# A change to a kernel

A Trainium2 kernel in Tile for eight cores. Each change is traced through the code before it is run; then its result is given, and at the end why.

## The inputs

From the reference program:

~~~python
kernel_name = 'mk_prb_d2_jaxref_r8_787103'
~~~

The reference program's inputs, by name, type and shape, before any split over the cores:

~~~text
L0_attn_inputs: bfloat16 [16, 512, 128]
L0_attn_W_q: bfloat16 [16, 128, 8]
L0_attn_b_q: bfloat16 [16, 8]
L0_attn_W_k: bfloat16 [16, 128, 8]
L0_attn_b_k: bfloat16 [16, 8]
L0_attn_W_v: bfloat16 [16, 128, 8]
L0_attn_b_v: bfloat16 [16, 8]
L0_attn_W_o: bfloat16 [128, 128]
L0_attn_b_o: bfloat16 [128]
L0_ffn_wf: bfloat16 [128, 128]
L0_ffn_uf: bfloat16 [128, 128]
L0_ffn_bf: bfloat16 [128]
L0_ffn_wi: bfloat16 [128, 128]
L0_ffn_ui: bfloat16 [128, 128]
L0_ffn_bi: bfloat16 [128]
L0_ffn_wc: bfloat16 [128, 128]
L0_ffn_uc: bfloat16 [128, 128]
L0_ffn_bc: bfloat16 [128]
L0_ffn_wo: bfloat16 [128, 128]
L0_ffn_uo: bfloat16 [128, 128]
L0_ffn_bo: bfloat16 [128]
L0_ffn_in_c: bfloat16 [128]
L1_attn_in_proj_weight: bfloat16 [384, 128]
L1_attn_in_proj_bias: bfloat16 [384]
L1_attn_rel_k_table: bfloat16 [33, 8]
L1_attn_rel_v_table: bfloat16 [33, 8]
L1_attn_out_w: bfloat16 [128, 128]
L1_attn_out_b: bfloat16 [128]
L1_ffn_router_w: bfloat16 [8, 128]
L1_ffn_gate_w: bfloat16 [8, 352, 128]
L1_ffn_up_w: bfloat16 [8, 352, 128]
L1_ffn_down_w: bfloat16 [8, 128, 352]
~~~

## The kernel

This version passes the check below. Parts that the changes do not touch are left out, as marked.

~~~python
from concourse import mybir
import concourse.bass as bass
from concourse.kernels.custom_comms.mesh import tile_mesh_alltoall_device, tile_mesh_allgather_device
AF = mybir.ActivationFunctionType
ALU = mybir.AluOpType
AX = mybir.AxisListType
f32 = mybir.dt.float32
f32r = mybir.dt.float32r
bf16 = mybir.dt.bfloat16
i32 = mybir.dt.int32
G8 = [list(range(8))]
EPS = 1e-5
# ... lines 13 to 18 left out
    }
def kernel(tc, ins, outs):
    nc = tc.nc
    V, S, PE, PL = nc.vector, nc.scalar, nc.tensor, nc.gpsimd
    I = {k: v[tuple(slice(None) for _ in v.shape)] for k, v in ins.items()}
    out = outs[0][:, :, :]
    pid = nc.partition_id()
    with tc.sbuf_pool(name="per", bufs=1) as per:
        def T(shape, dt, name):
# ... lines 28 to 41 stand in the diff
        nc.sync.dma_start(out=wnat[:, 8], in_=I["L0_attn_W_o"])
        nc.sync.dma_start(out=wnat[:, 9:12], in_=I["L1_attn_in_proj_weight"].rearrange("(t f) e -> f t e", t=3))
        nc.sync.dma_start(out=wnat[:, 12], in_=I["L1_attn_out_w"])
        brow = T([1, 8, 128], bf16, "brow")
        for n, k in enumerate(("L0_attn_b_q", "L0_ffn_bf", "L0_ffn_bi", "L0_ffn_bc", "L0_ffn_bo", "L0_attn_b_o", "L1_attn_out_b")):
            a = I[k]
            a = a.rearrange("h e -> (h e)") if len(a.shape) == 2 else a
            nc.gpsimd.dma_start(out=brow[0:1, n], in_=a.unsqueeze(0))
        bcol = T([128, 8], bf16, "bcol")
        nc.gpsimd.dma_start(out=bcol[:, 0:1], in_=I["L0_ffn_in_c"].unsqueeze(1))
        nc.gpsimd.dma_start(out=bcol[:, 1:2], in_=I["L0_attn_b_v"].rearrange("h e -> (h e)").unsqueeze(1))
        nc.gpsimd.dma_start(out=bcol[:, 2:5], in_=I["L1_attn_in_proj_bias"].rearrange("(t f) -> f t", t=3))
        rtab = T([33, 2, 8], bf16, "rtab")
        nc.gpsimd.dma_start(out=rtab[:, 0], in_=I["L1_attn_rel_k_table"])
        nc.gpsimd.dma_start(out=rtab[:, 1], in_=I["L1_attn_rel_v_table"])
        rw = T([8, 128], bf16, "rw")
        nc.gpsimd.dma_start(out=rw[:], in_=I["L1_ffn_router_w"])
        gun = T([128, 2, 3, 128], bf16, "gun")
        for n, k in enumerate(("gate", "up")):
            src = I["L1_ffn_%s_w" % k][0]
            nc.sync.dma_start(out=gun[:, n, 0:2], in_=src[0:256].rearrange("(c p) h -> p c h", p=128))
            nc.sync.dma_start(out=gun[0:96, n, 2], in_=src[256:352])
        dwn = T([128, 352], bf16, "dwn")
        nc.sync.dma_start(out=dwn[:], in_=I["L1_ffn_down_w"][0])
        idf = T([128, 128], f32, "idf")
        PL.memset(idf[:], 0.0)
        PL.affine_select(out=idf[:], in_=idf[:], compare_op=ALU.not_equal, fill=1.0, base=0, pattern=[[-1, 128]], channel_multiplier=1)
        idb = T([128, 128], bf16, "idb")
# ... lines 70 to 157 stand in the diff
                PE.matmul(p[:].rearrange("p h e -> p (h e)"), lhsT=xbl[:, 128 * n:128 * n + 128], rhs=wv[:].rearrange("p h e -> p (h e)"), start=False, stop=True)
                S.copy(vt[:, n, :, 0:8], p[:])
                V.tensor_tensor(out=vt[:, n, :, 8:16], in0=p[:], in1=vt[:, n, :, 0:8].bitcast(f32), op=ALU.subtract)
            wT = T([128, 9, 128], bf16, "wT")
            uT = T([128, 4, 128], f32, "uT")
            p1 = big(bf16)
            for n in range(8):
                PE.transpose(p1[:, 128 * n:128 * n + 128], wnat[:, n], idb[:])
            p1 = p1[:].rearrange("p (a b) -> p a b", a=8)
            V.tensor_scalar(out=wT[:, 0:2], in0=p1[:, 0:2], scalar1=0.5, scalar2=None, op0=ALU.mult)
            V.tensor_copy(wT[:, 2], p1[:, 2])
            V.tensor_copy(wT[:, 3], p1[:, 6])
            V.tensor_scalar(out=uT[:, 0:2], in0=p1[:, 3:5], scalar1=0.25, scalar2=None, op0=ALU.mult)
            V.tensor_scalar(out=uT[:, 2], in0=p1[:, 5], scalar1=0.5, scalar2=None, op0=ALU.mult)
            V.tensor_scalar(out=uT[:, 3], in0=p1[:, 7], scalar1=0.5, scalar2=None, op0=ALU.mult)
# ... lines 173 to 178 left out
            V.tensor_copy(wT[:, 4:9].rearrange("p a b -> p (a b)"), p2[:, 0:640])
            wsend = T([128, 1088], bf16, "wsend")
            PL.memset(wsend[:], 0.0)
            p3 = big(bf16)
            for n in range(2):
                for c in range(3):
                    r = 128 if c < 2 else 96
                    PE.transpose(p3[:, 352 * n + 128 * c:352 * n + 128 * c + r], gun[0:r, n, c], idb[0:r, 0:r])
            V.tensor_copy(wsend[:, 0:704], p3[:, 0:704])
            p4 = mis((128, 384), bf16)
            for c in range(3):
                r = 128 if c < 2 else 96
                PE.transpose(p4[0:r, 128 * c:128 * c + 128], dwn[:, 128 * c:128 * c + r], idb[:])
            V.tensor_copy(wsend[:, 704:960], p4[:, 0:256])
            V.tensor_copy(wsend[0:96, 960:1088], p4[0:96, 256:384])
# ... lines 194 to 214 stand in the diff
                C = state["C"]
                for k in range(3):
                    PE.matmul(gp[:, k, 64 * u:64 * u + 64], lhsT=uT[:, k], rhs=C[:], start=False, stop=True, skip_group_check=True)
                tg = wk.tile([128, 3, 64], f32, name="tg", bufs=2)
                S.activation(tg[:], gp[:, :, 64 * u:64 * u + 64], AF.Tanh)
                bb = wk.tile([128, 64], f32, name="bb", bufs=2)
                aa = wk.tile([128, 64], f32, name="aa", bufs=2)
                V.scalar_tensor_tensor(out=bb[:], in0=tg[:, 1], scalar=1.0, in1=tg[:, 2], op0=ALU.add, op1=ALU.mult)
                V.scalar_tensor_tensor(out=aa[:], in0=tg[:, 0], scalar=1.0, in1=C[:], op0=ALU.add, op1=ALU.mult)
# ... lines 224 to 288 stand in the diff
                for n in range(4):
                    i = 4 * half + n
# ... lines 291 to 306 stand in the diff
            eP = T([16, 16, 8], bf16, "eP")
            PL.memset(eP[:], 1.0)
            PL.affine_select(out=eP[:], in_=eP[:], compare_op=ALU.is_equal, fill=0.0, base=0, pattern=[[-1, 16], [0, 8]], channel_multiplier=1)
            oE = T([8, 8, 128], bf16, "oE")
            PL.memset(oE[:], 1.0)
            PL.affine_select(out=oE[:], in_=oE[:], compare_op=ALU.is_equal, fill=0.0, base=0, pattern=[[-1, 8], [0, 128]], channel_multiplier=1)
            sel = T([128, 8, 8, 16], bf16, "sel")
            V.tensor_copy(sel[:], idb[:].rearrange("p (l t) -> p l t", l=8).unsqueeze(2).to_broadcast([128, 8, 8, 16]))
            ramp = T([128, 8], f32, "ramp")
            for e in range(8):
                V.memset(ramp[:, e:e + 1], float(8 - e))
            pr = mis((128, 64))
            rrep = T([33, 16, 8], bf16, "rrep")
            V.tensor_copy(rrep[:], rtab[:, 0].unsqueeze(1).to_broadcast([33, 16, 8]))
            irep = T([33, 16, 8, 16], bf16, "irep")
            for t in range(16):
                PL.tensor_copy(irep[:, t], idb[0:33, 16 - t:32 - t].unsqueeze(1).to_broadcast([33, 8, 16]))
            PE.matmul(pr[:, 0:33], lhsT=rrep[:].rearrange("p a b -> p (a b)"), rhs=idb[0:33, 0:33], start=True, stop=True)
            rkT = T([128, 33], bf16, "rkT")
            V.tensor_copy(rkT[:], pr[:, 0:33])
            RK = T([128, 16, 8, 16], bf16, "RK")
            for t in range(16):
                V.tensor_tensor(out=RK[:, t], in0=mKh[:], in1=rkT[:, 16 - t:32 - t].unsqueeze(1).to_broadcast([128, 8, 16]), op=ALU.mult)
            pr = mis((128, 16, 8))
            for t in range(16):
                PE.matmul(pr[:, t], lhsT=irep[:, t].rearrange("p a b -> p (a b)"), rhs=rtab[:, 1], start=t == 0, stop=True, skip_group_check=True)
            RV = T([128, 16, 8, 8], bf16, "RV")
            for t in range(16):
                V.tensor_tensor(out=RV[:, t], in0=mV[:], in1=pr[:, t].unsqueeze(1).to_broadcast([128, 8, 8]), op=ALU.mult)
            pr = mis((128, 8), bf16)
            PE.transpose(pr[:], rw[:], idb[0:8, 0:8])
# ... lines 338 to 394 stand in the diff
            mx = wk.tile([128, 8, 2, 8], bf16, name="mx")
            for n in range(8):
                p = ps.tile([128, 2, 8, 16], bf16, name="pt", tag="a", bufs=2)
                for f in range(2):
                    PE.transpose(p[:, f].rearrange("p a b -> p (a b)"), sb[:, f, 128 * n:128 * n + 128], idb[:])
                V.tensor_reduce(mx[:, n].rearrange("p a b -> p (a b)"), p[:].rearrange("p f a b -> p (f a) b"), axis=AX.X, op=ALU.max)
            p = ps.tile([16, 1024], bf16, name="pm", tag="a", bufs=2)
            for n in range(8):
                PE.transpose(p[:, 128 * n:128 * n + 128], mx[:, n].rearrange("p a b -> p (a b)"), idb[:])
            mT = wk.tile([16, 1024], bf16, name="mT")
            V.tensor_copy(mT[:], p[:])
            pT = wk.tile([128, 2, 64, 16], bf16, name="pT")
            for f in range(2):
                for sh in range(2):
                    PE.matmul(ST[:, f, 32 * sh:32 * sh + 32].rearrange("p s t -> p (s t)"), lhsT=eN[:, f].rearrange("p a b -> p (a b)"), rhs=mT[:, 512 * sh:512 * sh + 512], start=False, stop=True, skip_group_check=True)
                S.activation(pT[:, f], ST[:, f], AF.Exp, scale=rsq8)
            pl = ps.tile([128, 8, 2, 8], f32, name="pl", tag="a", bufs=2)
            for n in range(8):
                for f in range(2):
                    PE.matmul(pl[:, n, f], lhsT=pT[:, f].rearrange("p s t -> p (s t)")[:, 128 * n:128 * n + 128], rhs=mV[:, :, 0], start=n == 0 and f == 0, stop=True, skip_group_check=True)
            rl = wk.tile([128, 8, 16], f32, name="rl")
            V.reciprocal(rl[:], pl[:].rearrange("p n f h -> p n (f h)"))
            rlb = wk.tile([128, 8, 16], bf16, name="rlb")
            V.tensor_copy(rlb[:], rl[:])
            p = ps.tile([16, 1024], bf16, name="pm", tag="a", bufs=2)
            for n in range(8):
                PE.transpose(p[:, 128 * n:128 * n + 128], rlb[:, n], idb[:])
            rT2 = wk.tile([16, 1024], bf16, name="rT2")
            V.tensor_copy(rT2[:], p[:])
            for sh in range(2):
                po = ps.tile([128, 32, 16], f32, name="po", tag="o", bufs=2)
                for f in range(2):
                    r = slice(64 * f, 64 * f + 64)
# ... lines 428 to 439 stand in the diff
                c = slice(128 * n, 128 * n + 128)
                PE.matmul(pl[:, n], lhsT=xT[:, c], rhs=rT[:], start=n == 0, stop=False, skip_group_check=True)
                PE.matmul(pl[:, n], lhsT=xTl[:, c], rhs=rT[:], start=False, stop=True, skip_group_check=True)
            lm = wk.tile([128, 8], f32, name="lm")
            V.tensor_reduce(lm[:], pl[:], axis=AX.X, op=ALU.max)
            eq = wk.tile([128, 8, 8], f32, name="eq")
            V.tensor_tensor(out=eq[:], in0=pl[:], in1=lm[:].unsqueeze(2).to_broadcast([128, 8, 8]), op=ALU.is_equal)
            V.tensor_tensor(out=eq[:], in0=eq[:], in1=ramp[:].unsqueeze(1).to_broadcast([128, 8, 8]), op=ALU.mult)
            V.tensor_reduce(lm[:], eq[:], axis=AX.X, op=ALU.max)
            oh = wk.tile([128, 8, 8], bf16, name="oh")
            V.tensor_tensor(out=oh[:], in0=eq[:], in1=lm[:].unsqueeze(2).to_broadcast([128, 8, 8]), op=ALU.is_equal)
            p = ps.tile([8, 1024], bf16, name="pe", tag="g", bufs=2)
            for n in range(8):
                PE.transpose(p[:, 128 * n:128 * n + 128], oh[:, n], idb[:])
            ohT = wk.tile([8, 1024], bf16, name="ohT")
# ... lines 455 to 463 stand in the diff
                    c = slice(512 * half, 512 * half + 512)
                    p = ps.tile([128, 512], f32, name="pmk", tag="g", bufs=2)
                    PE.matmul(p[:], lhsT=oE[:, e], rhs=ohT[:, c], start=True, stop=True)
                    V.tensor_tensor(out=xe[:, c], in0=p[:], in1=xT[:, c], op=ALU.mult)
                for ch in range(3):
                    r = 128 if ch < 2 else 96
                    for half in range(2):
                        c = slice(512 * half, 512 * half + 512)
                        pg = ps.tile([128, 512], f32, name="pg", tag="g", bufs=2)
                        pu = ps.tile([128, 512], f32, name="pu", tag="u", bufs=2)
                        PE.matmul(pg[0:r], lhsT=wall[:, e, 128 * ch:128 * ch + r], rhs=xe[:, c], start=True, stop=True)
                        PE.matmul(pu[0:r], lhsT=wall[:, e, 352 + 128 * ch:352 + 128 * ch + r], rhs=xe[:, c], start=True, stop=True)
                        sg = wk.tile([128, 512], bf16, name="sg", bufs=3)
                        S.activation(sg[0:r], pg[0:r], AF.Silu)
                        hh = wk.tile([128, 512], bf16, name="hh", bufs=3)
                        V.tensor_tensor(out=hh[0:r], in0=pu[0:r], in1=sg[0:r], op=ALU.mult)
                        for n in range(4):
                            i = 4 * half + n
                            PE.matmul(acc[:, i], lhsT=hh[0:r, 128 * n:128 * n + 128], rhs=wall[0:r, e, 704 + 128 * ch:832 + 128 * ch], start=False, stop=e == 7 and ch == 2, skip_group_check=True)
            fin = T([128, 8, 128], bf16, "fin")
            for half in range(2):
# ... lines 485 to 491 stand in the diff
~~~

## The check

Each version is built for the chip and then run in the instruction-level simulator with its race detector on. The run must end, and the outputs must be finite and agree with the reference within bounds. A version can fail by a data race, a semaphore race, a deadlock, NaN or inf, wrong values, a read of memory that it has not written, or a refusal by the build. The simulator fills memory that was never written with NaN and refuses most reads of bytes that still belong to an earlier tile. Tile gives a tile its slot at its first write; tiles of one tag take their slots in the order in which the code first writes them, while other ready work may be reordered; a deadlock over slots is found when the kernel is built.

## Change 1, to the kernel above

~~~diff
--- before.py
+++ after.py
@@ -28,14 +28,15 @@
             return per.tile(shape, dt, name=name)
         x = I["L0_attn_inputs"]
         xb = T([128, 2, 4, 128], bf16, "xb")
-        nc.sync.dma_start(out=xb[:], in_=x[bass.ds(pid * 2, 2)].rearrange("b (n p) d -> p b n d", p=128))
-        xs = T([128, 8, 128], bf16, "xs")
-        xsv = x.rearrange("(i u) s d -> u s i d", u=2)
-        for u in range(2):
-            nc.sync.dma_start(out=xs[64 * u:64 * u + 64], in_=xsv[u, bass.ds(pid * 64, 64)])
+        for b in range(2):
+            nc.sync.dma_start(out=xb[:, b], in_=x[bass.ds(pid * 2 + b, 1)].rearrange("b (p n) d -> (b p) n d", n=4))
         w48 = T([48, 1024], bf16, "w48")
         for n, k in enumerate(("q", "k", "v")):
-            nc.sync.dma_start(out=w48[16 * n:16 * n + 16], in_=I["L0_attn_W_" + k].rearrange("h d e -> h (d e)"))
+            nc.scalar.dma_start(out=w48[16 * n:16 * n + 16], in_=I["L0_attn_W_" + k].rearrange("h d e -> h (d e)"))
+        xs = T([128, 8, 128], bf16, "xs")
+        xsv = x.rearrange("t (r q n) d -> r q t (n d)", q=8, n=8)
+        for q in range(8):
+            nc.sync.dma_start(out=xs[16 * q:16 * q + 16].rearrange("p n d -> p (n d)"), in_=xsv[bass.ds(pid, 1), q].rearrange("r t f -> (r t) f"))
         wnat = T([128, 13, 128], bf16, "wnat")
         for n, k in enumerate(("wf", "wi", "wc", "uf", "ui", "uc", "wo", "uo")):
             nc.scalar.dma_start(out=wnat[:, n], in_=I["L0_ffn_" + k])
@@ -70,88 +71,108 @@
         V.tensor_copy(idb[:], idf[:])
         ones = T([128, 512], bf16, "ones")
         V.memset(ones[:], 1.0)
+        zc = T([128, 16], bf16, "zc")
+        V.memset(zc[:], 0.0)
+        V.memset(zc[:, 0:1], 1.0)
         def block_mask(name, rows, cols, p_per, c_per, val=1.0, base=0, dt=bf16):
             t = T([rows, cols // c_per, c_per], dt, name)
             PL.memset(t[:], val)
             PL.affine_select(out=t[:], in_=t[:], compare_op=ALU.is_ge, fill=0.0, base=-p_per * base, pattern=[[-p_per, cols // c_per], [0, c_per]], channel_multiplier=1)
             PL.affine_select(out=t[:], in_=t[:], compare_op=ALU.is_ge, fill=0.0, base=p_per * base + p_per - 1, pattern=[[p_per, cols // c_per], [0, c_per]], channel_multiplier=-1)
             return t
-        with tc.psum_pool(name="psA", bufs=1) as ps, tc.sbuf_pool(name="wkA", bufs=1) as wk, tc.tile_pool(name="dpA", bufs=1, space=bass.MemoryType.DRAM) as dp:
+        with tc.psum_pool(name="psA", bufs=1) as ps, tc.sbuf_pool(name="wkA", bufs=1) as wk:
             def big(dt=f32, n=1024):
                 return ps.tile([128, n], dt, name="s", tag="s", bufs=2)
             def mis(shape=(128, 512), dt=f32):
-                return ps.tile(list(shape), dt, name="m", tag="m", bufs=1)
-            def layer_norm(xt, dst, tag):
-                st = wk.tile([128, 8, 6], f32, name="st" + tag)
-                mv = wk.tile([128, 8, 2], f32, name="mv" + tag)
-                for n in range(8):
-                    V.bn_stats(st[:, n], xt(n))
-                for n in range(8):
+                return ps.tile(list(shape), dt, name="m", tag="m", bufs=2)
+            def layer_norm(xt, dst, tag, n0=0, n1=8):
+                w = n1 - n0
+                st = wk.tile([128, w, 6], f32, name="st" + tag)
+                mv = wk.tile([128, w, 2], f32, name="mv" + tag)
+                for n in range(w):
+                    V.bn_stats(st[:, n], xt(n0 + n))
+                for n in range(w):
                     V.bn_aggr(mv[:, n], st[:, n])
-                rs = rsqrt(mv[:, :, 1], wk, tag)
-                for n in range(8):
-                    V.tensor_scalar(out=dst[:, n], in0=xt(n), scalar1=mv[:, n, 0:1], scalar2=rs[:, n:n + 1], op0=ALU.subtract, op1=ALU.mult)
-            def rsqrt(var, pool, tag):
-                v = pool.tile([128, 8], f32, name="rv" + tag)
-                h = pool.tile([128, 8], f32, name="rh" + tag)
-                y = pool.tile([128, 8], f32, name="ry" + tag)
-                a = pool.tile([128, 8], f32, name="ra" + tag)
+                rs = rsqrt(mv[:, :, 1], tag, w)
+                for n in range(w):
+                    V.tensor_scalar(out=dst[:, n0 + n], in0=xt(n0 + n), scalar1=mv[:, n, 0:1], scalar2=rs[:, n:n + 1], op0=ALU.subtract, op1=ALU.mult)
+            def rsqrt(var, tag, w):
+                v = wk.tile([128, w], f32, name="rv" + tag)
+                h = wk.tile([128, w], f32, name="rh" + tag)
+                y = wk.tile([128, w], f32, name="ry" + tag)
+                a = wk.tile([128, w], f32, name="ra" + tag)
                 V.tensor_scalar(out=v[:], in0=var, scalar1=EPS, scalar2=None, op0=ALU.add)
+                V.tensor_scalar(out=a[:].bitcast(i32), in0=v[:].bitcast(i32), scalar1=1, scalar2=None, op0=ALU.logical_shift_right)
                 V.tensor_scalar(out=h[:], in0=v[:], scalar1=-0.5, scalar2=None, op0=ALU.mult)
-                V.tensor_scalar(out=a[:].bitcast(i32), in0=v[:].bitcast(i32), scalar1=1, scalar2=None, op0=ALU.logical_shift_right)
                 V.tensor_scalar(out=y[:].bitcast(i32), in0=a[:].bitcast(i32), scalar1=-1.0, scalar2=float(0x5F3759DF), op0=ALU.mult, op1=ALU.add)
                 for _ in range(3):
                     V.tensor_tensor(out=a[:], in0=y[:], in1=y[:], op=ALU.mult)
                     V.tensor_tensor(out=a[:], in0=a[:], in1=h[:], op=ALU.mult)
                     V.scalar_tensor_tensor(out=y[:], in0=a[:], scalar=1.5, in1=y[:], op0=ALU.add, op1=ALU.mult)
                 return y
-            def split_T(src, hi, lo):
-                p = big()
-                for n in range(8):
-                    PE.transpose(p[:, 128 * n:128 * n + 128], src[:, n], idf[:])
-                S.copy(hi, p[:])
-                V.tensor_tensor(out=lo, in0=p[:], in1=hi, op=ALU.subtract)
+            def split_T(src, hi, lo, n0, n1, perm=False):
+                for m in range(n0, n1, 4):
+                    p = mis()
+                    for n in range(4):
+                        PE.transpose(p[:, 128 * n:128 * n + 128], src[:, m + n], idf[:])
+                    c = slice(128 * m, 128 * m + 512)
+                    v = (lambda a: a.rearrange("k (p n) -> k n p", n=4)) if perm else (lambda a: a.rearrange("k (n p) -> k n p", n=4))
+                    pv_ = p[:].rearrange("k (n p) -> k n p", n=4)
+                    S.copy(v(hi[:, c]), pv_)
+                    V.tensor_tensor(out=v(lo[:, c]), in0=pv_, in1=v(hi[:, c]), op=ALU.subtract)
             xnb = wk.tile([128, 8, 128], f32, name="xnb")
-            layer_norm(lambda n: xb[:, n // 4, n % 4], xnb, "b")
             xbh = wk.tile([128, 1024], bf16, name="xbh")
             xbl = wk.tile([128, 1024], bf16, name="xbl")
-            split_T(xnb, xbh[:], xbl[:])
+            for b in range(2):
+                layer_norm(lambda n: xb[:, n // 4, n % 4], xnb, "b%d" % b, 4 * b, 4 * b + 4)
+                split_T(xnb, xbh, xbl, 4 * b, 4 * b + 4, perm=True)
             pw = mis((128, 8, 48), bf16)
             w48v = w48[:].rearrange("p (d e) -> p e d", e=8)
             for e in range(8):
                 PE.transpose(pw[:, e], w48v[:, e], idb[0:48, 0:48])
-            wqk = T([128, 2, 8, 16], bf16, "wqk")
+            wqk = T([128, 2, 16, 4, 8], bf16, "wqk")
             wv = T([128, 16, 8], bf16, "wv")
             for n in range(2):
-                V.tensor_copy(wqk[:, n], pw[:, :, 16 * n:16 * n + 16])
+                V.tensor_copy(wqk[:, n], pw[:, :, 16 * n:16 * n + 16].rearrange("p e h -> p h e").unsqueeze(2).to_broadcast([128, 16, 4, 8]))
             V.tensor_copy(wv[:].rearrange("p h e -> p e h"), pw[:, :, 32:48])
-            bq = T([1, 8, 16], bf16, "bq")
-            V.tensor_copy(bq[:].rearrange("p e h -> p h e"), brow[0:1, 0].rearrange("p (h e) -> p h e", e=8))
-            QS, KS = [], []
-            stq = wk.tile([56, 16, 512], bf16, name="stq")
-            stk = wk.tile([56, 16, 512], bf16, name="stk")
-            for b in range(2):
-                for n, dst in ((0, QS), (1, KS)):
+            wqk = wqk[:].rearrange("p n (g h) t e -> p n g (h t e)", g=4)
+            bm = block_mask("bm", 128, 16, 8, 1)
+            lom = T([128, 2], f32, "lom")
+            bmv = bm[:].rearrange("p (h a b) c -> p a b (h c)", a=2, b=2)
+            V.tensor_reduce(lom[:, 0:1], bmv[:, :, 1], axis=AX.XY, op=ALU.add)
+            V.tensor_reduce(lom[:, 1:2], bmv[:, 1], axis=AX.XY, op=ALU.add)
+            bq = T([1, 16, 4, 8], bf16, "bq")
+            V.tensor_copy(bq[:], brow[0:1, 0].rearrange("p (h e) -> p h e", e=8).unsqueeze(2).to_broadcast([1, 16, 4, 8]))
+            pb_ = mis((128, 4, 2))
+            for g in range(4):
+                PE.matmul(pb_[:, g], lhsT=bq[:].rearrange("p (g h) t e -> p g (h t e)", g=4)[:, g], rhs=ones[0:1, 0:2], start=g == 0, stop=True, skip_group_check=True)
+            bqc = T([128, 2, 4], f32, "bqc")
+            V.tensor_copy(bqc[:, 0], pb_[:, :, 0])
+            V.tensor_scalar(out=bqc[:, 1], in0=pb_[:, :, 0], scalar1=lom[:, 0:1], scalar2=None, op0=ALU.mult)
+            stq = wk.tile([128, 2, 4, 512], bf16, name="stq")
+            stk = wk.tile([128, 2, 4, 512], bf16, name="stk")
+            def project(b, g):
+                c = slice(512 * b, 512 * b + 512)
+                for n in range(2):
                     p = mis()
-                    w = wqk[:, n].rearrange("p e h -> p (e h)")
-                    c = slice(512 * b, 512 * b + 512)
-                    PE.matmul(p[:], lhsT=w, rhs=xbh[:, c], start=True, stop=False)
-                    PE.matmul(p[:], lhsT=w, rhs=xbl[:, c], start=False, stop=n == 1)
+                    PE.matmul(p[:], lhsT=wqk[:, n, g], rhs=xbh[:, c], start=True, stop=False)
+                    PE.matmul(p[:], lhsT=wqk[:, n, g], rhs=xbl[:, c], start=False, stop=True)
+                    him = wk.tile([128, 512], bf16, name="him", bufs=2)
                     if n == 0:
-                        PE.matmul(p[:], lhsT=bq[:].rearrange("p e h -> p (e h)"), rhs=ones[0:1, :], start=False, stop=True)
-                    hl = wk.tile([128, 2, 512], bf16, name="hl%d%d" % (b, n))
-                    hi, lo = hl[:, 0], hl[:, 1]
-                    S.copy(hi, p[:])
-                    V.tensor_tensor(out=lo, in0=p[:], in1=hi, op=ALU.subtract)
-                    st = (stq, stk)[n][32 * b:32 * b + 24]
-                    dr = dp.tile([128, 2, 512], bf16, name="dr%d%d" % (b, n))
-                    nc.sync.dma_start(out=dr[:], in_=hl[:])
-                    order = (0, 1, 0) if n == 0 else (0, 0, 1)
-                    for t in range(3):
-                        nc.sync.dma_start(out=st[8 * t:8 * t + 8], in_=dr[:, order[t]].rearrange("(d h) n -> d h n", h=16))
-                    dst.append(st)
-            vt = wk.tile([128, 8, 16, 18], f32r, name="vt")
-            V.tensor_copy(vt[:, :, :, 16:18], ones[:, 0:256].rearrange("p (a b c) -> p a b c", a=8, b=16))
+                        if b + g:
+                            V.tensor_scalar(out=him[:], in0=p[:], scalar1=lom[:, 0:1], scalar2=bqc[:, 1, g:g + 1], op0=ALU.mult, op1=ALU.add)
+                        else:
+                            S.activation(him[:], p[:], AF.Identity, scale=lom[:, 0:1], bias=bqc[:, 1, g:g + 1])
+                        V.scalar_tensor_tensor(out=stq[:, b, g], in0=p[:], scalar=bqc[:, 0, g:g + 1], in1=him[:], op0=ALU.add, op1=ALU.subtract)
+                    else:
+                        if b + g:
+                            V.tensor_scalar(out=him[:], in0=p[:], scalar1=lom[:, 1:2], scalar2=None, op0=ALU.mult)
+                        else:
+                            S.activation(him[:], p[:], AF.Identity, scale=lom[:, 1:2])
+                        V.tensor_tensor(out=stk[:, b, g], in0=p[:], in1=him[:], op=ALU.subtract)
+            project(0, 0)
+            vt = wk.tile([128, 8, 16, 32], f32r, name="vt")
+            V.tensor_copy(vt[:, :, :, 16:32].rearrange("p a b c -> p (a b) c"), zc[:].unsqueeze(1).to_broadcast([128, 128, 16]))
             for n in range(8):
                 p = mis((128, 16, 8))
                 PE.matmul(p[:].rearrange("p h e -> p (h e)"), lhsT=xbh[:, 128 * n:128 * n + 128], rhs=wv[:].rearrange("p h e -> p (h e)"), start=True, stop=False)
@@ -194,21 +215,33 @@
             wall = T([128, 8, 1088], bf16, "wall")
             tile_mesh_allgather_device(tc, wall[:], wsend[:], "R P F -> S P R F", replica_groups=G8)
             xns = wk.tile([128, 8, 128], f32, name="xns")
-            layer_norm(lambda n: xs[:, n], xns, "s")
             xsh = wk.tile([128, 1024], bf16, name="xsh")
             xsl = wk.tile([128, 1024], bf16, name="xsl")
-            split_T(xns, xsh[:], xsl[:])
+            layer_norm(lambda n: xs[:, n], xns, "s")
+            split_T(xns, xsh, xsl, 0, 8)
             bc32 = T([128, 8], f32, "bc32")
             V.tensor_copy(bc32[:, 0:5], bcol[:, 0:5])
             C = T([128, 64], f32, "C0")
             V.tensor_scalar(out=C[:], in0=ones[:, 0:64], scalar1=bc32[:, 0:1], scalar2=2.0, op0=ALU.mult, op1=ALU.mult)
             state = {"C": C}
+            selh = T([64, 8, 128], bf16, "selh")
+            V.tensor_copy(selh[:].rearrange("p n (q t) -> p (n q) t", t=16), idb[0:64, 0:64].unsqueeze(2).to_broadcast([64, 64, 16]))
+            xb2 = T([128, 8, 128], f32, "xb2")
+            cst = T([128, 2, 128], f32, "cst")
+            pc = mis((128, 2, 128))
+            for n, (c, w) in enumerate(((1, 4), (4, 8))):
+                PE.matmul(pc[:, n], lhsT=bcol[:, c:c + 1].to_broadcast([128, 128]), rhs=wT[:, w], start=n == 0, stop=False, skip_group_check=True)
+                PE.matmul(pc[:, n], lhsT=ones[0:1, 0:128], rhs=brow[0:1, 5 + n], start=False, stop=True, skip_group_check=True)
+            V.tensor_copy(cst[:], pc[:])
+            for n in range(8):
+                PL.tensor_tensor(out=xb2[:, n], in0=xs[:, n], in1=cst[:, 0], op=ALU.add)
             def gate_x(t2):
                 gp = ps.tile([128, 3, 128], f32, name="g", tag="g", bufs=1)
-                c = slice(128 * t2, 128 * t2 + 128)
+                xv = lambda a: a[:].rearrange("p (s t) -> p t s", t=16)[:, 2 * t2:2 * t2 + 2]
                 for k in range(3):
-                    PE.matmul(gp[:, k], lhsT=wT[:, k], rhs=xsh[:, c], start=k == 0, stop=False, skip_group_check=True)
-                    PE.matmul(gp[:, k], lhsT=wT[:, k], rhs=xsl[:, c], start=False, stop=False, skip_group_check=True)
+                    gk = gp[:, k].rearrange("p (t s) -> p t s", t=2)
+                    PE.matmul(gk, lhsT=wT[:, k], rhs=xv(xsh), start=k == 0, stop=False, skip_group_check=True)
+                    PE.matmul(gk, lhsT=wT[:, k], rhs=xv(xsl), start=False, stop=False, skip_group_check=True)
                     PE.matmul(gp[:, k], lhsT=bfi[:, k], rhs=ones[0:1, 0:128], start=False, stop=False, skip_group_check=True)
                 return gp
             def step(gp, u):
@@ -224,65 +257,84 @@
                 C2 = wk.tile([128, 64], f32, name="C", bufs=3)
                 V.scalar_tensor_tensor(out=C2[:], in0=aa[:], scalar=0.5, in1=bb[:], op0=ALU.mult, op1=ALU.add)
                 state["C"] = C2
-            recv = T([128, 8, 2, 2, 64], bf16, "recv")
+            recv = T([128, 8, 2, 128], bf16, "recv")
+            rcp = T([128, 2, 64, 16], bf16, "rcp")
             rsq8 = 8 ** -0.5
-            def expo(sp, keep):
-                P = wk.tile([128, 1024], f32r, name="P", bufs=7)
-                S.activation(P[:], sp[:], AF.Exp, scale=rsq8)
-                v = keep(P)
-                PL.affine_select(out=v, in_=v, compare_op=ALU.is_ge, fill=0.0, base=0, pattern=[[0, v.shape[1]], [1, 128]], channel_multiplier=-1)
-                return P
-            gp = None
-            for b in range(2):
-                O = wk.tile([128, 4, 16, 8], f32, name="O", bufs=2)
-                q, k = QS[b], KS[b]
-                for g in range(4):
-                    tiles = []
-                    for hh in range(4):
-                        h = 4 * g + hh
-                        sp = big()
-                        kb = lambda j: k[:, h, 128 * j:128 * j + 128]
-                        PE.matmul(sp[:, 0:384], lhsT=kb(0), rhs=q[:, h, 128:512], start=True, stop=True)
-                        PE.matmul(sp[:, 384:512], lhsT=kb(0), rhs=q[:, h, 0:128], start=True, stop=True)
-                        PE.matmul(sp[:, 512:640], lhsT=kb(3), rhs=q[:, h, 384:512], start=True, stop=True)
-                        PE.matmul(sp[:, 640:1024], lhsT=kb(1), rhs=q[:, h, 128:512], start=True, stop=True)
-                        tiles.append(expo(sp, lambda P: P[:, 384:768].rearrange("p (a b) -> p a b", a=3)))
+            def attend(b, g, mid):
+                r = lambda hh: slice(32 * hh, 32 * hh + 32)
+                kk = lambda hh, j: stk[r(hh), b, g, 128 * j:128 * j + 128]
+                qq = lambda hh, j: stq[r(hh), b, g, 128 * j:512]
+                tiles = []
+                for hh in range(4):
                     sp = big()
-                    for hh in range(4):
-                        h = 4 * g + hh
-                        PE.matmul(sp[:, 256 * hh:256 * hh + 256], lhsT=k[:, h, 256:384], rhs=q[:, h, 256:512], start=True, stop=True)
-                    tiles.append(expo(sp, lambda P: P[:].rearrange("p (a b) -> p a b", a=4)[:, :, 0:128]))
-                    pv = ps.tile([128, 4, 4, 18], f32, name="pv", tag="pv", bufs=2)
-                    first = True
-                    for hh in range(4):
-                        for i in range(4):
-                            for j in range(i + 1):
-                                if j == 0:
-                                    P, c = tiles[hh], (384 if i == 0 else 128 * (i - 1))
-                                elif j == 1:
-                                    P, c = tiles[hh], 640 + 128 * (i - 1)
-                                elif j == 3:
-                                    P, c = tiles[hh], 512
-                                else:
-                                    P, c = tiles[4], 256 * hh + 128 * (i - 2)
-                                PE.matmul(pv[:, i, hh], lhsT=P[:, c:c + 128], rhs=vt[:, 4 * b + j, 4 * g + hh], start=first, stop=j == i, skip_group_check=True)
-                                first = False
-                    rec = wk.tile([128, 4, 4], f32, name="rec", bufs=2)
-                    V.reciprocal(rec[:], pv[:, :, :, 16])
-                    os_ = wk.tile([128, 16, 8], f32, name="os", bufs=2)
-                    V.tensor_reduce(os_[:], pv[:, :, :, 0:16].rearrange("p i h (t d) -> p (i h) d t", t=2), axis=AX.X, op=ALU.add)
-                    V.tensor_tensor(out=O[:, :, 4 * g:4 * g + 4], in0=os_[:].rearrange("p (i h) d -> p i h d", i=4), in1=rec[:].unsqueeze(3).to_broadcast([128, 4, 4, 8]), op=ALU.mult)
-                    gp = gate_x(4 * b + g)
-                    step(gp, 0)
-                    step(gp, 1)
+                    PE.matmul(sp[:, 0:512], lhsT=kk(hh, 0), rhs=qq(hh, 0), start=True, stop=True)
+                    PE.matmul(sp[:, 512:640], lhsT=kk(hh, 3), rhs=qq(hh, 3), start=True, stop=True)
+                    PE.matmul(sp[:, 640:1024], lhsT=kk(hh, 1), rhs=qq(hh, 1), start=True, stop=True)
+                    P = wk.tile([128, 1024], f32r, name="P", bufs=8)
+                    S.activation(P[:], sp[:], AF.Exp, scale=rsq8)
+                    for v in (P[:, 0:128].unsqueeze(1), P[:, 512:768].rearrange("p (a b) -> p a b", a=2)):
+                        PL.affine_select(out=v, in_=v, compare_op=ALU.is_ge, fill=0.0, base=0, pattern=[[0, v.shape[1]], [1, 128]], channel_multiplier=-1)
+                    tiles.append(P)
+                    mid(hh)
+                sp = big()
+                for hh in range(4):
+                    PE.matmul(sp[:, 256 * hh:256 * hh + 256], lhsT=kk(hh, 2), rhs=qq(hh, 2), start=True, stop=True)
+                P2 = wk.tile([128, 1024], f32r, name="P", bufs=8)
+                S.activation(P2[:], sp[:], AF.Exp, scale=rsq8)
+                v = P2[:].rearrange("p (a b) -> p a b", a=4)[:, :, 0:128]
+                PL.affine_select(out=v, in_=v, compare_op=ALU.is_ge, fill=0.0, base=0, pattern=[[0, 4], [1, 128]], channel_multiplier=-1)
+                pv = ps.tile([128, 512], f32, name="pv", tag="pv", bufs=1)
+                for hh in range(4):
+                    P = tiles[hh]
+                    w = lambda j: vt[:, 4 * b + j, 4 * g + hh]
+                    PE.matmul(pv[r(hh), :], lhsT=w(0), rhs=P[:, 0:512], start=True, stop=False, skip_group_check=True)
+                    PE.matmul(pv[r(hh), 128:512], lhsT=w(1), rhs=P[:, 640:1024], start=False, stop=False, skip_group_check=True)
+                    PE.matmul(pv[r(hh), 384:512], lhsT=w(3), rhs=P[:, 512:640], start=False, stop=False, skip_group_check=True)
+                for hh in range(4):
+                    PE.matmul(pv[r(hh), 256:512], lhsT=vt[:, 4 * b + 2, 4 * g + hh], rhs=P2[:, 256 * hh:256 * hh + 256], start=False, stop=True, skip_group_check=True)
+                return pv
+            def normalise(pv, O, g):
+                ov = wk.tile([128, 512], f32, name="ov", bufs=2)
+                V.tensor_copy(ov[:], pv[:])
+                pt = mis((128, 4, 4, 32))
+                for i in range(4):
+                    PE.transpose(pt[:, i].rearrange("p h c -> p (h c)"), ov[:, 128 * i:128 * i + 128], idf[:])
+                rec = wk.tile([128, 4, 4], f32, name="rec", bufs=2)
+                V.reciprocal(rec[:], pt[:, :, :, 16])
+                os_ = wk.tile([128, 16, 8], f32, name="os", bufs=2)
+                V.tensor_reduce(os_[:], pt[:, :, :, 0:16].rearrange("p i h (t d) -> p (i h) d t", t=2), axis=AX.X, op=ALU.add)
+                V.tensor_tensor(out=O[:, :, 4 * g:4 * g + 4], in0=os_[:].rearrange("p (i h) d -> p i h d", i=4), in1=rec[:].unsqueeze(3).to_broadcast([128, 4, 4, 8]), op=ALU.mult)
+            work = [(b, g) for b in range(2) for g in range(4)]
+            Os = [wk.tile([128, 4, 16, 8], f32, name="O%d" % b) for b in range(2)]
+            pend = None
+            def finish_batch(b):
                 po = mis((128, 8, 64))
                 for i in range(4):
-                    PE.transpose(po[:].rearrange("p r s -> p (r s)")[:, 128 * i:128 * i + 128], O[:, i].rearrange("p h d -> p (h d)"), idf[:])
+                    PE.transpose(po[:].rearrange("p r s -> p (r s)")[:, 128 * i:128 * i + 128], Os[b][:, i].rearrange("p h d -> p (h d)"), idf[:])
                 send = wk.tile([128, 8, 2, 64], bf16, name="send%d" % b)
                 S.copy(send[:, :, 0], po[:])
                 V.tensor_tensor(out=send[:, :, 1], in0=po[:], in1=send[:, :, 0], op=ALU.subtract)
-                tile_mesh_alltoall_device(tc, recv[:, :, :, b], send[:], "R P S t s -> S P R t s", replica_groups=G8)
+                tile_mesh_alltoall_device(tc, recv[:, :, b], send[:].rearrange("p s a b -> p s (a b)"), "R P S f -> S P R f", replica_groups=G8)
+                for a, eng in ((0, V.tensor_copy), (1, S.copy)):
+                    eng(rcp[:, a].rearrange("p (n q) (r b) -> p b n q r", n=8, b=2)[:, b], recv[:, :, b, 64 * a:64 * a + 64].rearrange("p r (q n) -> p n q r", n=8))
+            for w, (b, g) in enumerate(work):
+                gp = gate_x(w)
+                def mid(hh):
+                    if hh == 0 and w + 1 < 8:
+                        project(*work[w + 1])
+                    if hh in (1, 3):
+                        step(gp, hh // 2)
+                pv = attend(b, g, mid)
+                normalise(pv, Os[b], g)
+                if g == 3:
+                    finish_batch(b)
             C = state["C"]
+            ph = mis((64, 128))
+            PE.matmul(ph[:], lhsT=C[:], rhs=uT[:, 3], start=True, stop=False)
+            PE.matmul(ph[:], lhsT=ones[0:1, 0:64], rhs=brow[0:1, 4], start=False, stop=True)
+            hc = wk.tile([64, 2, 128], bf16, name="hc")
+            S.copy(hc[:, 0], ph[:])
+            V.tensor_tensor(out=hc[:, 1], in0=ph[:], in1=hc[:, 0], op=ALU.subtract)
             xh = T([128, 8, 128], f32, "xh")
             for half in range(2):
                 p = mis((128, 4, 128))
@@ -291,16 +343,19 @@
                     c = slice(128 * i, 128 * i + 128)
                     PE.matmul(p[:, n], lhsT=xsh[:, c], rhs=wT[:, 3], start=n == 0, stop=False, skip_group_check=True)
                     PE.matmul(p[:, n], lhsT=xsl[:, c], rhs=wT[:, 3], start=False, stop=False, skip_group_check=True)
-                    PE.matmul(p[:, n], lhsT=ones[0:1, 0:128], rhs=brow[0:1, 4], start=False, stop=False, skip_group_check=True)
-                    for u in range(2):
-                        PE.matmul(p[64 * u:64 * u + 64, n], lhsT=C[:], rhs=uT[:, 3], start=False, stop=True, skip_group_check=True)
+                    for a in range(2):
+                        PE.matmul(p[:, n], lhsT=selh[:, i], rhs=hc[:, a], start=False, stop=a == 1, skip_group_check=True)
                 hs = wk.tile([128, 4, 128], f32, name="hs", bufs=2)
                 S.activation(hs[:], p[:], AF.Tanh)
-                PL.tensor_tensor(out=xh[:, 4 * half:4 * half + 4], in0=hs[:], in1=xs[:, 4 * half:4 * half + 4], op=ALU.add)
+                PL.tensor_tensor(out=xh[:, 4 * half:4 * half + 4], in0=hs[:], in1=xb2[:, 4 * half:4 * half + 4], op=ALU.add)
             mK = block_mask("mK", 128, 128, 8, 16)
             mKh = T([128, 8, 16], bf16, "mKh")
             PL.tensor_tensor(out=mKh[:].rearrange("p a b -> p (a b)"), in0=mK[:].rearrange("p a b -> p (a b)"), in1=block_mask("mK2", 128, 128, 8, 16, base=8)[:].rearrange("p a b -> p (a b)"), op=ALU.add)
             mV = block_mask("mV", 128, 64, 16, 8)
+            mKc = T([128, 8], f32, "mKc")
+            PL.tensor_copy(mKc[:], mKh[:, :, 0])
+            mVc = T([128, 8], f32, "mVc")
+            PL.tensor_copy(mVc[:], mV[:, :, 0])
             eN = T([16, 2, 8, 16], bf16, "eN")
             PL.memset(eN[:], -1.0)
             PL.affine_select(out=eN[:].rearrange("p a b c -> p (a b) c"), in_=eN[:].rearrange("p a b c -> p (a b) c"), compare_op=ALU.is_equal, fill=0.0, base=0, pattern=[[-1, 16], [0, 16]], channel_multiplier=1)
@@ -338,57 +393,53 @@
             rT = T([128, 8], bf16, "rT")
             V.tensor_copy(rT[:], pr[:])
             x2 = T([128, 8, 128], f32, "x2")
+            xn2 = wk.tile([128, 8, 128], f32, name="xn2")
+            xT = T([128, 1024], bf16, "xT")
+            xTl = T([128, 1024], bf16, "xTl")
             for half in range(2):
                 p = mis((128, 4, 128))
                 for n in range(4):
-                    i = 4 * half + n
-                    PE.matmul(p[:, n], lhsT=bcol[:, 1:2].to_broadcast([128, 128]), rhs=wT[:, 4], start=n == 0, stop=False, skip_group_check=True)
-                    PE.matmul(p[:, n], lhsT=ones[0:1, 0:128], rhs=brow[0:1, 5], start=False, stop=False, skip_group_check=True)
-                    for t in range(2):
-                        PE.matmul(p[:, n], lhsT=recv[:, i, t].rearrange("p b s -> p (b s)"), rhs=wT[:, 4], start=False, stop=t == 1, skip_group_check=True)
+                    for a in range(2):
+                        PE.matmul(p[:, n], lhsT=rcp[:, a, 8 * (4 * half + n):8 * (4 * half + n) + 8].rearrange("p q t -> p (q t)"), rhs=wT[:, 4], start=n == 0 and a == 0, stop=a == 1, skip_group_check=True)
                 V.tensor_tensor(out=x2[:, 4 * half:4 * half + 4], in0=p[:], in1=xh[:, 4 * half:4 * half + 4], op=ALU.add)
-            xn2 = wk.tile([128, 8, 128], f32, name="xn2")
-            layer_norm(lambda n: x2[:, n], xn2, "2")
-            xT = T([128, 1024], bf16, "xT")
-            xTl = T([128, 1024], bf16, "xTl")
-            split_T(xn2, xT[:], xTl[:])
-        O1 = T([128, 16, 64], bf16, "O1")
+                layer_norm(lambda n: x2[:, n], xn2, "2%d" % half, 4 * half, 4 * half + 4)
+                split_T(xn2, xT, xTl, 4 * half, 4 * half + 4)
+        O1 = T([128, 64, 16], bf16, "O1")
         with tc.psum_pool(name="psB", bufs=1) as ps, tc.sbuf_pool(name="wkB", bufs=1) as wk:
-            qT = wk.tile([128, 16, 64], bf16, name="qT")
-            kT = wk.tile([128, 64, 16], bf16, name="kT")
+            qk = wk.tile([128, 2, 64, 16], bf16, name="qk")
             for n in range(2):
                 for half in range(2):
-                    p = ps.tile([128, 8, 64], f32, name="pq", tag="a", bufs=2)
-                    PE.matmul(p[:].rearrange("p t s -> p (t s)"), lhsT=wT[:, 5 + n], rhs=xT[:, 512 * half:512 * half + 512], start=True, stop=True)
-                    d = qT[:, 8 * half:8 * half + 8] if n == 0 else kT[:, :, 8 * half:8 * half + 8].rearrange("p s t -> p t s")
-                    S.activation(d, p[:], AF.Identity, bias=bc32[:, 2 + n:3 + n])
+                    p = ps.tile([128, 512], f32, name="pq", tag="a", bufs=2)
+                    PE.matmul(p[:], lhsT=wT[:, 5 + n], rhs=xT[:, 512 * half:512 * half + 512], start=True, stop=True)
+                    S.activation(qk[:, n].rearrange("p s t -> p (s t)")[:, 512 * half:512 * half + 512], p[:], AF.Identity, bias=bc32[:, 2 + n:3 + n])
+            qT = qk[:, 0]
             Kb = wk.tile([128, 64, 8, 16], bf16, name="Kb")
-            for n in range(4):
-                V.tensor_tensor(out=Kb[:, 16 * n:16 * n + 16], in0=kT[:, 16 * n:16 * n + 16].unsqueeze(2).to_broadcast([128, 16, 8, 16]), in1=mKh[:].unsqueeze(1).to_broadcast([128, 16, 8, 16]), op=ALU.mult)
-            Vb = wk.tile([128, 64, 2, 8, 8], bf16, name="Vb")
-            xst = wk.tile([128, 64, 16], bf16, name="xst")
-            PL.tensor_copy(xst[:], xT[:].rearrange("p (t s) -> p s t", s=64))
+            for h in range(8):
+                V.tensor_scalar(out=Kb[:, :, h], in0=qk[:, 1], scalar1=mKc[:, h:h + 1], scalar2=None, op0=ALU.mult)
+            Vb = wk.tile([128, 8, 8, 2, 8, 8], bf16, name="Vb")
             vn = wk.tile([128, 8, 128], bf16, name="vn")
             for half in range(2):
                 p = ps.tile([128, 4, 128], f32, name="pvn", tag="a", bufs=2)
                 for m in range(4):
                     n = 4 * half + m
-                    PE.matmul(p[:, m], lhsT=xst[:, 8 * n:8 * n + 8].rearrange("p s t -> p (s t)"), rhs=wT[:, 7], start=m == 0, stop=True, skip_group_check=True)
+                    PE.matmul(p[:, m], lhsT=xT[:, 128 * n:128 * n + 128], rhs=wT[:, 7], start=m == 0, stop=True, skip_group_check=True)
                 S.copy(vn[:, 4 * half:4 * half + 4], p[:])
-            Vbv = Vb[:].rearrange("p (g l) f h d -> p l g f (h d)", l=8)
-            for l in range(8):
-                for half in range(2):
+            for half in range(2):
+                for l in range(8):
                     p = ps.tile([128, 4, 128], f32, name="pvv", tag="a", bufs=2)
                     PE.matmul(p[:].rearrange("p a b -> p (a b)"), lhsT=sel[:, l].rearrange("p a b -> p (a b)"), rhs=vn[:, 4 * half:4 * half + 4].rearrange("p a b -> p (a b)"), start=True, stop=True)
-                    V.tensor_tensor(out=Vbv[:, l, 4 * half:4 * half + 4], in0=p[:].rearrange("p g (f x) -> p g f x", f=2), in1=mV[:].rearrange("p h d -> p (h d)").unsqueeze(1).unsqueeze(1).to_broadcast([128, 4, 2, 64]), op=ALU.mult)
+                    S.copy(Vb[:, 4 * half:4 * half + 4, l].rearrange("p n f h d -> p n (f h d)"), p[:])
+                for h in range(8):
+                    v = Vb[:, 4 * half:4 * half + 4].rearrange("p n q f h d -> p h (n q f) d")[:, h]
+                    V.tensor_scalar(out=v, in0=v, scalar1=mVc[:, h:h + 1], scalar2=None, op0=ALU.mult)
             ST = ps.tile([128, 2, 64, 16], f32, name="ST", tag="ST")
             for f in range(2):
                 r = slice(64 * f, 64 * f + 64)
                 for sh in range(2):
                     for t in range(16):
-                        PE.matmul(ST[:, f, 32 * sh:32 * sh + 32, t], lhsT=RK[r, t].rearrange("p a b -> p (a b)"), rhs=qT[r, t, 32 * sh:32 * sh + 32], start=t == 0, stop=False, skip_group_check=True)
+                        PE.matmul(ST[:, f, 32 * sh:32 * sh + 32, t], lhsT=RK[r, t].rearrange("p a b -> p (a b)"), rhs=qT[r, 32 * sh:32 * sh + 32, t], start=t == 0, stop=False, skip_group_check=True)
                     for s in range(32 * sh, 32 * sh + 32):
-                        PE.matmul(ST[:, f, s], lhsT=Kb[r, s].rearrange("p a b -> p (a b)"), rhs=qT[r, :, s], start=False, stop=True, skip_group_check=True)
+                        PE.matmul(ST[:, f, s], lhsT=Kb[r, s].rearrange("p a b -> p (a b)"), rhs=qT[r, s], start=False, stop=True, skip_group_check=True)
             sb = wk.tile([128, 2, 1024], bf16, name="sb")
             for f in range(2):
                 S.copy(sb[:, f], ST[:, f].rearrange("p s t -> p (s t)"))
@@ -428,12 +479,12 @@
                     for t in range(16):
                         PE.matmul(po[r, :, t], lhsT=RV[:, t].rearrange("p a b -> p (a b)"), rhs=pT[:, f, 32 * sh:32 * sh + 32, t], start=t == 0, stop=False, skip_group_check=True)
                     for s in range(32):
-                        PE.matmul(po[r, s], lhsT=Vb[:, 32 * sh + s, f].rearrange("p a b -> p (a b)"), rhs=pT[:, f, 32 * sh + s], start=False, stop=True, skip_group_check=True)
+                        PE.matmul(po[r, s], lhsT=Vb[:, 4 * sh + s // 8, s % 8, f].rearrange("p a b -> p (a b)"), rhs=pT[:, f, 32 * sh + s], start=False, stop=True, skip_group_check=True)
                 pb = ps.tile([128, 512], f32, name="pb", tag="a", bufs=2)
                 PE.matmul(pb[:], lhsT=eP[:].rearrange("p a b -> p (a b)"), rhs=rT2[:, 512 * sh:512 * sh + 512], start=True, stop=True)
                 rb = wk.tile([128, 512], f32, name="rb", bufs=2)
                 S.copy(rb[:], pb[:])
-                V.tensor_tensor(out=O1[:, :, 32 * sh:32 * sh + 32], in0=po[:].rearrange("p s t -> p t s"), in1=rb[:].rearrange("p (s t) -> p t s", t=16), op=ALU.mult)
+                V.tensor_tensor(out=O1[:, 32 * sh:32 * sh + 32], in0=po[:], in1=rb[:].rearrange("p (s t) -> p s t", t=16), op=ALU.mult)
         with tc.psum_pool(name="psC", bufs=1) as ps, tc.sbuf_pool(name="wkC", bufs=1) as wk:
             pl = ps.tile([128, 8, 8], f32, name="plg", tag="g", bufs=2)
             for n in range(8):
@@ -455,9 +506,8 @@
             V.tensor_copy(ohT[:], p[:])
             acc = ps.tile([128, 8, 128], f32, name="acc", tag="acc")
             for i in range(8):
-                PE.matmul(acc[:, i], lhsT=bcol[:, 4:5].to_broadcast([128, 128]), rhs=wT[:, 8], start=i % 4 == 0, stop=False, skip_group_check=True)
-                PE.matmul(acc[:, i], lhsT=ones[0:1, 0:128], rhs=brow[0:1, 6], start=False, stop=False, skip_group_check=True)
-                PE.matmul(acc[:, i], lhsT=O1[:, 2 * i:2 * i + 2].rearrange("p t s -> p (t s)"), rhs=wT[:, 8], start=False, stop=False, skip_group_check=True)
+                PE.matmul(acc[:, i], lhsT=O1[:, 8 * i:8 * i + 8].rearrange("p s t -> p (s t)"), rhs=wT[:, 8], start=i % 4 == 0, stop=False, skip_group_check=True)
+                PL.tensor_tensor(out=x2[:, i], in0=x2[:, i], in1=cst[:, 1], op=ALU.add)
             for e in range(8):
                 xe = wk.tile([128, 1024], bf16, name="xe", bufs=2)
                 for half in range(2):
@@ -485,7 +535,6 @@
                 V.tensor_tensor(out=fin[:, 4 * half:4 * half + 4], in0=acc[:, 4 * half:4 * half + 4], in1=x2[:, 4 * half:4 * half + 4], op=ALU.add)
             every = wk.tile([128, 8, 1024], bf16, name="every")
             tile_mesh_allgather_device(tc, every[:], fin[:].rearrange("p a b -> p (a b)"), "R P F -> S P R F", replica_groups=G8)
-            ov = out.rearrange("(i u) (r s) d -> u r s i d", u=2, r=8)
-            for u in range(2):
-                for r in range(8):
-                    nc.sync.dma_start(out=ov[u, r], in_=every[64 * u:64 * u + 64, r].rearrange("p (i d) -> p i d", d=128))
+            ov = out.rearrange("t (r q n) d -> q t r (n d)", q=8, n=8)
+            for q in range(8):
+                (nc.sync, nc.scalar)[q % 2].dma_start(out=ov[q], in_=every[16 * q:16 * q + 16])
~~~

### Trace

**1. The diff, hunk by hunk.**
- Loads: `xb` row becomes 4p+n per batch, `xs` row becomes 16q+t, and `w48` moves to the scalar queue.
- Setup: `zc` is new; `dp` and the DRAM bounce are gone; tag `m` goes to bufs=2; `layer_norm` and `split_T` work on ranges.
- Projection: `wqk` is replicated fourfold; `lom`, `bqc` and `him` are new; `stq`/`stk` become [128,2,4,512]; `vt` widens to 32 columns.
- Mixer: `xb2`, `cst`, `selh` and a strided `gate_x` are new.
- Attention: `attend` uses 32-row groups, tags `s`, `pv`, `P`, and column tiles of `pv`. `normalise`, `finish_batch` and `rcp` are new.
- Later: `hc`, `mKc`, `mVc`, (s t) order in layer 1, `cst` added on Pool, and a new output view.

**2. PSUM space in psA.** `s`: 1024 fp32 = 4096 B = 2 banks, times 2 = 4. `m`: 2 KiB, times 2 = 2 banks. `g`: 3·128·4 = 1536 B, 1 bank. `pv`: 2048 B, 1 bank. The sum is exactly 8 and fits. In SBUF `stq`+`stk` fall from 32 to 16 KiB and `hl` (8 KiB) goes. `vt` rises from 9 to 16 KiB, `P` by 4, and the other new tiles are a few KiB each, so growth is small.

**3. Do the loads and orders agree?** `xb` holds position 4p+n. `split_T(..., perm=True)` writes column 4p+n, so `xbh` is in natural position order and the causal blocks of 128 hold. `xs` has s=8q+n on partition 16q+t, and unpermuted columns 128n+16q+t. `xv` reads (s t) with s'=8n+q, so the columns of `C` are in s' order. `selh[k, n, 16q+t]` is the identity at k=8n+q, which selects that column. `rcp` takes `(q n)` to `n q r`, the same s', with t=2r+b. The final view `q t r (n d)` matches partitions 16q+t. Orders agree throughout.

**4. The masks.** `bm` group = partition//8 = 4·hh+t. `bmv[:, :, 1]` picks t odd and `bmv[:, 1]` picks t of 2 and 3. So `stq` is hi, lo, hi, lo and `stk` is hi, hi, lo, lo. The 32-row dot product is the full (hi+lo)(hi+lo). At t even `him` is 0 times the product plus masked bias `bqc[:,1]`, which is 0 as well, so no residue is left.

**5. Is everything written before it is read?** `project(0,0)` runs before the loop, and `project(*work[w+1])` at hh=0 of trip w. At w=0 it writes (0,1), at w=3 (1,0), and at w=7 `w + 1 < 8` skips it. Each (b,g) is written a trip before `attend` reads it. `vt` columns 16:32 come from `zc`, with 1 at column 16 and zeros after, so `rec` reads the softmax sum. `recv` is fully written by its all-to-all before `rcp` reads it. All reads have writers.

**6. Slots.** `g` has one slot: `gate_x(w)` is written after both `step` calls of trip w-1 in program order, and those read the previous `gp`. `pv` has one slot, read by `V.tensor_copy(ov[:], pv[:])` before the next trip. `P` has 8 slots and five tiles per trip; each is last read in its own trip. `m` has two slots and each tile is consumed before a third is first written. No cycle appears.

**7. `pv` column tiles.** Four heads write `pv[r(hh), ...]`, quadrants 0 to 3 of one bank. `first_mm` clears only bank × written quadrant, so `start=True` of hh=1 leaves the bits of hh=0 alone. Column tiles may share a bank on disjoint partitions. The float32r operands raise a question: the Trainium skill's PSUM page says float32r forces col_grp=0xf, yet the clearing was measured to follow the written quadrants. It does not say that a float32r output at partition 32 is refused. This stays a lesser risk.

**8. Row tiles of the scores.** `kk` and `qq` slice partitions `32 * hh` to `32 * hh + 32`, so the contraction is 32 rows and hh=0..3 land on row tiles 0, 32, 64 and 96. In the per-head loop each hh opens its own `sp = big()`: hh=0 takes one slot, hh=1 the other, and hh=2 waits for the Exp that reads slot 0. No two row tiles share a bank there without a wait between them.

**9. The fifth score tile.** After that loop comes a single `sp = big()` and
`PE.matmul(sp[:, 256 * hh:256 * hh + 256], lhsT=kk(hh, 2), rhs=qq(hh, 2), start=True, stop=True)`.
Bytes: hh=0 writes 0..1023 and hh=1 writes 1024..2047, both in the tile's first bank. hh=2 and hh=3 write the second bank. All four write partitions 0..127, hence every quadrant.

Is there anything between hh=0 and hh=1? They are adjacent on the tensor queue, with no wait and no reader in between. They sit on different row groups, so they run concurrently; the Trainium skill's TensorE page gives starts about 4 ns apart for packed row tiles, with in-order starts and ends, which is not exclusion over a 256-column stream. Its PSUM page states that different row tiles may not access one bank at the same time, that software must order them, and that such writes raise `PSUM_COLLISION` at 4 or more fp32 columns. Here there are 256.

Does Tile close it? Between two TensorE instructions it gives queue order only, which is enough except across row tiles. So the conflict stands, in each of the 8 trips, twice per trip. The removed code had all heads of a batch on one row tile, `[32 * b:32 * b + 24]`, so it did not meet this.

**10. Other row tiles in one bank.** `ST[:, f]` gives each f its own two banks. `ones[0:1]` and `selh` (64 rows) start at row 0 and overlap the full-array matmuls in their bank, so they share row groups. None of these is a pair of disjoint row tiles.

**11. Remaining operands.** Pool touches only SBUF (`xb2`, `x2`, `mKc`). Each Vector operation has one PSUM input at most. `O1` and `Vb` indices: s=32·sh+s gives `4 * sh + s // 8, s % 8`, correct.

**12. Weighing.** Values and slots come out right. The certain fault is the shared `sp` tile: hh=0 and hh=1 on disjoint row groups write one bank with nothing between them. The lesser risk is a build refusal of float32r at a column offset, which no stated rule supports; a checker that sees only queue order on TensorE would let the version through. The forecast is a PSUM bank conflict in the first `attend`.

Verdict before the run: it fails with a data race (chance of passing: 40 in 100).

### Result

The version failed with a data race.

~~~text
concourse.bass_interp.WorkerRaceCondition: Worker process crashed during simulation: 1 (exit code 1), 2 (exit code 1), 3 (exit code 1), 4 (exit code 1), 5 (exit code 1), 6 (exit code 1), 7 (exit code 1), 8 (exit code 1)
Worker 1 raised bass_rust.PsumBankConflict: PSUM bank conflict (core 0): PE WRITE(s_553) and the earlier PE WRITE(s_553) both use PSUM bank 4, partitions 0-31, and nothing orders them: the earlier instruction is PE instruction #149 and engine PE is only synchronized with PE instructions through #129. PSUM collision: two Tensor Engine matmuls from different row tiles (stationary operands at SBUF partitions 0 and 32, tiling mode 32x128) write the same PSUM bank quadrant (partitions 0-127 and 0-127) without ordering. The PE array runs different row tiles of one tiling mode concurrently; on trn2 t [cut]
Prior Instruction I-554 :  PE Matmult wait:S[Activation_88]>=15 out=[dt.float32@s_553_set:[[1024, 128], [1, 256]]] in=[dt.bfloat16@stq_284_set+256:[[4096, 32], [1, 256]], dt.bfloat16@stk_285_set+256:[[4096, 32], [1, 128]]] start_tensor_calc=True stop_tensor_calc=True tile_size=(32, 128) tile_position=(0, 0) ldweights=False  layer=timed_kernel
Current Instruction I-555 :  PE Matmult out=[dt.float32@s_553_set+256:[[1024, 128], [1, 256]]] in=[dt.bfloat16@stq_284_set+131328:[[4096, 32], [1, 256]], dt.bfloat16@stk_285_set+131328:[[4096, 32], [1, 128]]] start_tensor_calc=True stop_tensor_calc=True tile_size=(32, 128) tile_position=(32, 0) ldweights=False  layer=timed_kernel
Prior Instruction Traceback:
File "kernel.py", line 327, in kernel
pv = attend(b, g, mid)
File "kernel.py", line 281, in attend
PE.matmul(sp[:, 256 * hh:256 * hh + 256], lhsT=kk(hh, 2), rhs=qq(hh, 2), start=True, stop=True)
~~~

## Trying a fix

Step 9 found this fault. I-554 and I-555 are its hh=0 and hh=1 matmuls into `s_553`, at row tiles 0 and 32 in PSUM bank 4, unordered because PE is synchronized only through #129. Each of the four row tiles needs its own bank. The message is cut after "on trn2 t".

~~~diff
--- before.py
+++ after.py
@@ -277,9 +277,10 @@
                     tiles.append(P)
                     mid(hh)
-                sp = big()
+                sps = [big() for _ in range(2)]
                 for hh in range(4):
-                    PE.matmul(sp[:, 256 * hh:256 * hh + 256], lhsT=kk(hh, 2), rhs=qq(hh, 2), start=True, stop=True)
+                    PE.matmul(sps[hh // 2][:, 512 * (hh % 2):512 * (hh % 2) + 256], lhsT=kk(hh, 2), rhs=qq(hh, 2), start=True, stop=True)
                 P2 = wk.tile([128, 1024], f32r, name="P", bufs=8)
-                S.activation(P2[:], sp[:], AF.Exp, scale=rsq8)
+                for m in range(2):
+                    S.activation(P2[:, 512 * m:512 * m + 512].rearrange("p (a b) -> p a b", a=2), sps[m][:].rearrange("p (a b) -> p a b", a=2)[:, :, 0:256], AF.Exp, scale=rsq8)
                 v = P2[:].rearrange("p (a b) -> p a b", a=4)[:, :, 0:128]
                 PL.affine_select(out=v, in_=v, compare_op=ALU.is_ge, fill=0.0, base=0, pattern=[[0, 4], [1, 128]], channel_multiplier=-1)
~~~

The four heads now write four different banks, the two slots of tag `s`, and each slot's first write waits for the Exp of its previous tile. The two Exp calls read only written columns and fill all 1024 columns of `P2` in the old order. PSUM stays at 8 banks, and no slot cycle appears. The remaining risk is a fault that the first stop hid: the float32r column tiles of `pv`, the strided exchanges or the reordered layer 1. Chance of passing: 72 in 100.

The patched version was refused by the build.

~~~text
(Matmult: I-567)Source Kernel "test_kernel:timed_kernel"File "kernel.py",line 291 [INTERNAL_ERROR] [NCC_IXCG864] ISA check failed - Please open a support ticket at https:/issues/new. You may also be able to obtain more information using the 'XLA_IR_DEBUG' and 'XLA_HLO_DEBUG' environment variables.
~~~

### A second try, on top of the first

The race no longer shows: the build now stops at another fault, which it hid. Counted from the first message, line 281 is the score matmul; the first patch adds one line after it, so line 291 is `PE.matmul(pv[r(hh), :], lhsT=w(0), ...)`. If tiles and instructions share one number series, as `s_553` and I-554 suggest, I-567 is likely hh=1, at PSUM partition 32. Both operands are float32r; the Trainium skill's PSUM page says such a matmul forces the column mask to all four groups. That likely conflicts with a column tile past 0, the risk weighed in step 7. The change set it off with `pv[r(hh), ...]`. The three accumulating lines for hh=1 to 3 share it. A repair must start each float32r output at partition 0, retaining precision and orientation.

~~~diff
--- before.py
+++ after.py
@@ -285,17 +285,16 @@
                 v = P2[:].rearrange("p (a b) -> p a b", a=4)[:, :, 0:128]
                 PL.affine_select(out=v, in_=v, compare_op=ALU.is_ge, fill=0.0, base=0, pattern=[[0, 4], [1, 128]], channel_multiplier=-1)
-                pv = ps.tile([128, 512], f32, name="pv", tag="pv", bufs=1)
+                ov = wk.tile([128, 512], f32, name="ov", bufs=2)
                 for hh in range(4):
+                    pv = ps.tile([32, 512], f32, name="pv", tag="pv", bufs=1)
                     P = tiles[hh]
                     w = lambda j: vt[:, 4 * b + j, 4 * g + hh]
-                    PE.matmul(pv[r(hh), :], lhsT=w(0), rhs=P[:, 0:512], start=True, stop=False, skip_group_check=True)
-                    PE.matmul(pv[r(hh), 128:512], lhsT=w(1), rhs=P[:, 640:1024], start=False, stop=False, skip_group_check=True)
-                    PE.matmul(pv[r(hh), 384:512], lhsT=w(3), rhs=P[:, 512:640], start=False, stop=False, skip_group_check=True)
-                for hh in range(4):
-                    PE.matmul(pv[r(hh), 256:512], lhsT=vt[:, 4 * b + 2, 4 * g + hh], rhs=P2[:, 256 * hh:256 * hh + 256], start=False, stop=True, skip_group_check=True)
-                return pv
-            def normalise(pv, O, g):
-                ov = wk.tile([128, 512], f32, name="ov", bufs=2)
-                V.tensor_copy(ov[:], pv[:])
+                    PE.matmul(pv[:], lhsT=w(0), rhs=P[:, 0:512], start=True, stop=False, skip_group_check=True)
+                    PE.matmul(pv[:, 128:512], lhsT=w(1), rhs=P[:, 640:1024], start=False, stop=False, skip_group_check=True)
+                    PE.matmul(pv[:, 384:512], lhsT=w(3), rhs=P[:, 512:640], start=False, stop=False, skip_group_check=True)
+                    PE.matmul(pv[:, 256:512], lhsT=w(2), rhs=P2[:, 256 * hh:256 * hh + 256], start=False, stop=True, skip_group_check=True)
+                    V.tensor_copy(ov[r(hh)], pv[:])
+                return ov
+            def normalise(ov, O, g):
                 pt = mis((128, 4, 4, 32))
                 for i in range(4):
~~~

Every float32r output now starts at partition 0, and four copies place the heads on the quadrants of `ov` that the transposes read. Tag `pv` still takes one bank; each head's first write waits for the previous head's copy, which needs finished matmuls and, at hh=0, a free slot of `ov`, released after an earlier trip's transposes, so no slot cycle arises. The risks are a refusal of the narrow output even at partition 0, of a copy that shifts quadrants, or a later fault that no run has reached yet. Chance of passing: 72 in 100.

The patched version passed the check.

The patched version was not run on a chip. The pass bears out four banks for four row tiles, and builds with `pv` at partition 0; it does not prove the forced column mask as the reason for the refusal. "The race no longer shows" was an inference until this run: change 1 held the same float32r lines and yet stopped at the race, which suggests, but does not prove, that the detector had already let the first patch through. "Each of the four row tiles needs its own bank" is stricter than the rule: row tiles may share a bank where a wait orders their writes. The patch cures the race but gives up the shared four-head `pv` bank and its single evacuation.

## Why change 1 failed

The deciding rule stands in the Trainium skill's PSUM page and in the first message: different row tiles may not write one bank at once, and software must order them. Queue order is not enough. The kernel before change 1 had the same shared tile, but it sliced `stq`/`stk` at `32 * b`, so all heads of a batch used one row tile. A chip would be harmed (not run here): the page measured error 1004 for such writes at 4 or more fp32 columns, and here there are 256.

The refusal is less settled. Its line is a float32r matmul into `pv[r(hh), :]`, and the version builds once every head's output starts at partition 0. The message names no rule, and the forced column mask remains an inference. Before the change the float32r matmuls wrote `pv[:, i, hh]` over all partitions, so no float32r output at a column tile past 0 arose.

The trace in hindsight. The forecast of a data race was right, and step 9 decided it with step 8's row tiles; both hold. Recounted, the 8 PSUM banks, the 32 to 16 KiB and 9 to 16 KiB figures, the mask patterns, the s' order and the count of two conflicting pairs per trip hold. Step 7's doubt about float32r outputs at partitions 32 and up is not settled in general: the first patch was refused at such a line, and the patched version, which starts them all at 0, passed. That proves neither a ban on every such output nor its reason. The doubt whether the checker sees only queue order on TensorE is settled: it treats different row tiles of one tiling mode that write the same PSUM bank quadrant as unordered when, as here, only the TensorE queue stands between them. The deciding steps rest on printed lines; the sum of step 2 takes `p2`, whose allocation is left out, to be of tag `s` or `m`.

To carry over. When a change moves matmul operands to different 32-row start partitions, list for each PSUM bank the row groups that write it. Two different row tiles of one tiling mode that write one bank and quadrant need an ordering beyond the TensorE queue.
